# A change to a kernel

A Trainium2 kernel in raw Bass. Each change is traced through the code before it is run; then its result is given, and at the end why.

## The inputs

From the reference program:

~~~python
kernel_name = 'mk_seq_postln_d1_jaxref_r8_88bb48'
~~~

The reference program's inputs, by name, type and shape:

~~~text
L0_attn_X: float32 [8, 256, 256]
L0_attn_ln_g: float32 [256]
L0_attn_ln_b: float32 [256]
L0_attn_Wq: float32 [256, 256]
L0_attn_bq: float32 [256]
L0_attn_Wk: float32 [256, 256]
L0_attn_bk: float32 [256]
L0_attn_Wv: float32 [256, 256]
L0_attn_bv: float32 [256]
L0_attn_Wo: float32 [256, 256]
L0_attn_bo: float32 [256]
L0_ffn_gate_w: float32 [64, 256]
L0_ffn_gate_up_proj: float32 [64, 256, 192]
L0_ffn_down_proj: float32 [64, 96, 256]
L0_ffn_shared_gate_w: float32 [192, 256]
L0_ffn_shared_up_w: float32 [192, 256]
L0_ffn_shared_down_w: float32 [256, 192]
~~~

## The kernel

This version passes the check below. Parts that the changes do not touch are left out, as marked.

~~~python
from contextlib import ExitStack
import numpy as np
import concourse.bass as bass
from concourse import mybir
ALU = mybir.AluOpType
ACT = mybir.ActivationFunctionType
AX = mybir.AxisListType.X
F32 = mybir.dt.float32
BF16 = mybir.dt.bfloat16
U32 = mybir.dt.uint32
P = 128
D = 256
KD = D // P
NB = 8
S = 256
TILES = S // P
NT = NB * TILES
T = NB * S
NH = 16
# ... lines 20 to 22 left out
TOPK = 6
CAP = 64
FI = 96
# ... lines 26 to 31 stand in the diff
STACK = 6 * DH
NEGMAX = 3
MASKED = -1e30
SENT = 2
C_PROB = D
C_SENT = C_PROB + E
C_SLOT = C_SENT + SENT
# ... lines 39 to 44 stand in the diff
RRING = 3
def moe_block_kernel(nc, io):
    with ExitStack() as ctx:
        def sb(name, shape, dt=F32):
            return ctx.enter_context(nc.sbuf_tensor(name, shape, dt))
        def sem(name):
            return ctx.enter_context(nc.semaphore(name))
        def sems(name, n):
            return [sem(f"{name}{i}") for i in range(n)]
        def dram(name, shape, dt=F32):
            return nc.dram_tensor(name, shape, dt, kind="Internal").ap()
# ... lines 56 to 67 stand in the diff
        wq = sb("wq", [P, KD, D])
        wk = sb("wk", [P, KD, D])
        wv = sb("wv", [P, KD, D])
        wo = sb("wo", [P, NH // 4, D])
# ... lines 72 to 77 left out
        bias3 = sb("bias3", [3, 2, D], BF16)
        x_all = sb("x_all", [P, NT, D])
# ... lines 80 to 87 left out
        qs = sb("qs", [STACK + NEGMAX, 2, NH, S], BF16)
        ks = sb("ks", [STACK + NEGMAX, 2, NH, S], BF16)
# ... lines 90 to 94 left out
        probs = sb("probs", [P, 2, 3 * 512])
        rowsum = sb("rowsum", [P, S])
        rinv = sb("rinv", [P, S])
        oT = sb("oT", [P, NH // 4, S])
# ... lines 99 to 103 left out
        row = sb("row", [P, 2, TILES, ROW])
# ... lines 105 to 117 left out
        slot_idx = sb("slot_idx", [P, 2, TILES, 8], U32)
# ... lines 119 to 121 left out
        zeros = sb("zeros", [P, 4 * ROW])
# ... lines 123 to 131 left out
        dest_idx = sb("dest_idx", [P, GRING], U32)
        stats3 = sb("stats3", [P, 2, 6])
        mv3 = sb("mv3", [P, 2, 2])
        ve3 = sb("ve3", [P, 2])
# ... lines 136 to 143 stand in the diff
        result = rest[:]
        weights_flat = wgu[:].rearrange("p n e k i -> p (n e k i)")
        routed = weights_flat[:, 0:RRING * TOPK * D].rearrange("p (c j d) -> p c j d", c=RRING, j=TOPK)
        y = weights_flat[:, RRING * TOPK * D:(RRING * TOPK + 4) * D].rearrange("p (c d) -> p c d", c=4)
        psM = [ctx.enter_context(nc.psum_tensor(f"psM{i}", [P, 512], F32)) for i in range(2)]
        psE = [ctx.enter_context(nc.psum_tensor(f"psE{i}", [P, 512], F32)) for i in range(2)]
        psO = [ctx.enter_context(nc.psum_tensor(f"psO{i}", [P, 512], F32)) for i in range(2)]
        psG = [ctx.enter_context(nc.psum_tensor(f"psG{i}", [P, 512], F32)) for i in range(2)]
        wq_in = sem("wq_in")
        wkv_in = sem("wkv_in")
        weights_in = sem("weights_in")
        small_in = sem("small_in")
        bias3_in = sem("bias3_in")
        filled = sem("filled")
        x_in = sems("x_in", 3)
        consts = sem("consts")
        pool_step = sem("pool_step")
# ... lines 161 to 172 left out
        rest_done = sem("rest_done")
# ... lines 174 to 176 left out
        vs_done = sem("vs_done")
        parts_out = sems("parts_out", 2)
        stack_in = sems("stack_in", 2)
# ... lines 180 to 182 left out
        negmaxT_ps = sem("negmaxT_ps")
        negmaxT_done = sem("negmaxT_done")
# ... lines 185 to 191 stand in the diff
        oT_done = sem("oT_done")
        wo_ps = sem("wo_ps")
# ... lines 194 to 198 left out
        x1_done = sem("x1_done")
# ... lines 200 to 203 left out
        hraw_done = sem("hraw_done")
        route_step = sem("route_step")
# ... lines 206 to 212 stand in the diff
        hT_ps = sem("hT_ps")
# ... lines 214 to 220 stand in the diff
        wexp_in = sems("wexp_in", WRING)
        gT_ps = sem("gT_ps")
# ... lines 223 to 245 left out
        def count(b, per, k):
            it, c = b
            v = per * c + k
            return v if it is None else it * (2 * per) + v
        def count_half(b, per, k):
            it, c = b
            v = per * (c // 2) + k
            return v if it is None else it * per + v
        def wait(eng, s, value):
            if isinstance(value, int) and value <= 0:
                return
            eng.wait_ge(s, value)
        def wait_alone(eng, s, value):
            if isinstance(value, int) and value <= 0:
                return
            eng.wait_ge(s, value)
            if not isinstance(value, int):
                eng.nop(nofuse=True)
        def later(b, n):
            return (b[0], b[1] + n)
        def par(b):
# ... lines 267 to 290 stand in the diff
            with eng.Fori(0, NPAIR // WRING - 2) as it:
                for c in range(WRING, 2 * WRING):
                    step((it, c))
            for c in range(NPAIR - WRING, NPAIR):
                step((None, c))
        def nth(p, per, k):
            it, c = p
            v = per * c + k
            return v if it is None else it * (WRING * per) + v
        def nth_slot(p, ring, per, k):
            it, c = p
# ... lines 302 to 305 left out
        def _(sp):
# ... lines 307 to 323 left out
            def stack(b):
# ... lines 325 to 331 left out
                for m in range(2):
                    heads = slice(HH * m, HH * m + HH)
                    for part, (c0, n) in enumerate(COPIES):
                        sp.dma_start(qs[DH * c0:DH * (c0 + n), par(b), heads, :],
                                     src[m, 0:DH * n]).then_inc(stack_in[par(b)], 16)
                        sp.dma_start(ks[DH * c0:DH * (c0 + n), par(b), heads, :],
                                     src[2 + m, DH * part:DH * (part + 1)].unsqueeze(0).broadcast_to(
                                         (n, DH, HH * S))).then_inc(stack_in[par(b)], 16)
            def negmax_rows(b):
                wait_alone(sp, negmaxT_done, count(b, 1, 1))
# ... lines 342 to 370 stand in the diff
            def load_pair(p):
                c = p[1] % GRING
                wait_alone(sp, eo_low, nth(p, 1, 1 - GRING))
                wait_alone(sp, eo_high, nth(p, 1, 1 - GRING))
                wait_alone(sp, dest_done, nth(p, 1, 1 - GRING))
# ... lines 376 to 407 left out
        def _(pool):
            g = nc.gpsimd
            g.memset(zeros[:], 0.0).then_inc(pool_step, 1)
            g.memset(ident[:], 0.0).then_inc(pool_step, 1)
            g.memset(before[:], 1.0).then_inc(pool_step, 1)
# ... lines 413 to 425 stand in the diff
                   allow_small_or_imprecise_dtypes=True).then_inc(consts, 1)
            for i in range(2):
                g.iota(row[:, i, :, C_DEST:C_DEST + 8], [[TOPK * P, TILES], [1, 8]],
                       base=1 + (i - 2) * TOPK * S, channel_multiplier=TOPK,
# ... lines 430 to 436 stand in the diff
                for e in range(2):
                    pool.dma_start(wgu[:, p, e], gu_rows[p, :, e]).then_inc(wexp_first, 16)
                pool.dma_start(wdn[:, p], dn_rows[p]).then_inc(wexp_first, 16)
            flat = routed_d.rearrange("(p n) d -> p (n d)", p=P)
            blank = 4 * D
            per_part = T * TOPK // P * D
# ... lines 443 to 449 stand in the diff
                wait(pool, ve1_done, count(b, 1, 1))
                g.tensor_tensor(rstd1[:], ve1[:], neg_half[:], ALU.pow).then_inc(rstd1_done, 1)
            def power_mid(b):
                wait_alone(pool, mv2_done, count(b, TILES, TILES))
# ... lines 454 to 494 stand in the diff
                wait_alone(pool, eo_high, nth(p, 1, 1))
                wait_alone(pool, dest_done, nth(p, 1, 1))
                g.indirect_dma_start(out=routed_d, out_offset=bass.IndirectOffsetOnAxis(
                    ap=dest_idx[:, c:c + 1], axis=0), in_=eo[:, c], in_offset=None,
                    bounds_check=T * TOPK - 1, oob_is_err=False).then_inc(eo_out[c], 16)
# ... lines 500 to 508 left out
        def _(act):
# ... lines 510 to 517 left out
            def split_qk(b):
                if b[0] is None and b[1] == 0:
                    act.wait_ge(setup_v, 4)
                before_b = later(b, -1)
                if before_b[0] is not None or before_b[1] >= 0:
                    wait(act, parts_out[par(before_b)], count_half(before_b, 16, 16))
                for i in range(2):
                    wait(act, qk_ps, count(b, 2, i + 1))
                    for m in range(2):
                        s.activation(parts[:, 2 * i + m, 0], psG[1 - i][:, m * S:(m + 1) * S], ACT.Identity,
                                     bias=cols[:, 4 + 2 * i + m:5 + 2 * i + m]).then_inc(part1_done, 1)
                    wait(act, rest_done, count(b, 4, 2 * i + 2))
                    s.copy(parts[:, 2 * i:2 * i + 2, 1], rest[:, 2 * i:2 * i + 2]).then_inc(part2_done, 1)
            def values(b):
                wait(act, v_ps, count(b, 1, 1))
# ... lines 533 to 540 stand in the diff
                        wait(act, pv_ps, count(b, 4, max(grp - 1, 0)))
                    s.activation(probs[:, grp % 2, 512 * j:512 * (j + 1)], psE[u % 2][:],
                                 ACT.Exp).then_inc(exp_done, 1)
            def negmax_out(b):
                wait(act, negmaxT_ps, count(b, 1, 1))
                prev = later(b, -1)
                if prev[0] is not None or prev[1] >= 0:
                    wait(act, negmax_in[par(prev)], count_half(prev, 48, 48))
                s.copy(negmaxT[:], psG[1][0:3 * NH, 0:S // 2].bitcast(BF16)).then_inc(negmaxT_done, 1)
            def x1T_out(b):
                wait(act, x1T_ps, count(b, 1, 1))
                wait(act, gate_ps, count(b, 2, 0))
                s.copy(x1T[:].rearrange("p k t -> p (k t)"), psG[0][:]).then_inc(x1T_done, 1)
            def gate_out(b):
                for t in range(TILES):
                    wait(act, gate_ps, count(b, 2, t + 1))
                    wait(act, route_step, count(b, ROUTE_STEPS, 0))
# ... lines 558 to 581 stand in the diff
                s.activation(h_gate[:, t], hraw[:, bass.ds(tile_of(b, t), 1), 0:SI].rearrange("p o n -> p (o n)"),
                             ACT.Silu).then_inc(h_silu, 1)
            def shared_T(b, t):
                wait(act, hT_ps, count(b, TILES, t + 1))
                wait(act, sd_ps, count(b, TILES, t - 1))
                s.copy(hT[:, t].rearrange("p c q -> p (c q)"), psM[t][0:FI, 0:2 * P]).then_inc(hT_done, 1)
# ... lines 588 to 622 left out
        def _(dve):
# ... lines 624 to 637 left out
            dve.wait_ge(bias_split, 3)
# ... lines 639 to 645 stand in the diff
            def x_tiles(b, t=None):
# ... lines 647 to 659 stand in the diff
                    v.tensor_scalar(xn[:, t], x_tiles(b, t), mv1[:, t, 0:1], rstd1[:, t:t + 1],
                                    ALU.subtract, ALU.mult).then_inc(xn_done, 1)
            def split_qk(b):
                for i in range(2):
                    for m in range(2):
                        mm = 2 * i + m
                        wait(dve, part1_done, count(b, 4, 2 * i + 2))
                        v.scalar_tensor_tensor(rest[:, mm], psG[1 - i][:, m * S:(m + 1) * S],
                                               cols[:, 4 + mm:5 + mm], parts[:, mm, 0], ALU.add,
                                               ALU.subtract).then_inc(rest_done, 1)
                    wait(dve, part2_done, count(b, 2, i + 1))
                    two = slice(2 * i, 2 * i + 2)
                    v.tensor_tensor(parts[:, two, 2], rest[:, two], parts[:, two, 1],
                                    ALU.subtract).then_inc(part3_done, 1)
            def maxima(b, lo, hi):
                for u in range(lo, hi):
                    wait(dve, peak_ps, count(b, 12, u + 1))
                    if u < 4:
                        out, src = negmax[:, 0, 4 * u:4 * u + 4], psM[u % 2][:].rearrange("p (h k) -> p h k", h=4)
                    else:
                        w = u - 4
                        out, src = negmax[:, 1, 2 * w:2 * w + 2], psM[u % 2][:].rearrange("p (h k) -> p h k", h=2)
                    v.tensor_reduce(out, src, AX, ALU.max, negate=True).then_inc(peak_read, 1)
# ... lines 683 to 704 left out
            def norm_mid(b):
                wait(dve, wo_ps, count(b, 1, 1))
                v.tensor_tensor(z[:], psG[0][:].rearrange("p (t d) -> p t d", t=TILES), x_tiles(b),
                                ALU.add).then_inc(z_done, 1)
# ... lines 709 to 712 left out
                for t in range(TILES):
# ... lines 714 to 727 stand in the diff
                    wait_alone(dve, route_step, count(b, ROUTE_STEPS, done[0]))
# ... lines 729 to 734 stand in the diff
                                      ALU.subtract))
                wait(dve, lexp_done, count(b, 1, 1))
                chained(v.reduce_sum(lsum[:], lexp[:], AX))
                chained(v.reciprocal(linv[:], lsum[:]))
                chained(v.tensor_tensor(r[:, :, C_PROB:C_PROB + E], lexp[:],
                                        linv[:].unsqueeze(2).broadcast_to((P, TILES, E)), ALU.mult))
                loose(v.max(top8[:, 0], r[:, 0, C_PROB:C_SENT + SENT]))
                chained(v.max(top8[:, 1], r[:, 1, C_PROB:C_SENT + SENT]))
                loose(v.match_replace(left[:, 0], top8[:, 0], r[:, 0, C_PROB:C_SENT + SENT], -1.0))
# ... lines 744 to 749 stand in the diff
                v.tensor_tensor(slot[:], rank, slot_base[:], ALU.add).then_inc(rank_read, 1)
                wait_alone(dve, rank_read, count(b, 1, 2))
                loose(v.tensor_tensor(earlier[:, 0], earlier[:, 1], chosen[:, 1], ALU.add))
                chained(v.tensor_tensor(slot[:], slot[:], kept[:], ALU.mult))
                loose(v.max(r[:, 0, C_SLOT:C_SLOT + 8], slot[:, 0]))
                chained(v.max(r[:, 1, C_SLOT:C_SLOT + 8], slot[:, 1]))
# ... lines 756 to 783 stand in the diff
                v.tensor_tensor(h[:, t], h_gate[:, t],
# ... lines 785 to 794 stand in the diff
                wait_alone(dve, slots_in[c], nth_slot(p, GRING, 16, 16))
                v.tensor_scalar(own_slot[:], own_slot[:], float(P), None, ALU.add).then_inc(dest_step, 1)
                wait_alone(dve, dest_step, nth(p, 3, 1))
                v.scalar_tensor_tensor(match[:], gx[:, c, C_SLOT:C_SLOT + 8], own_slot[:], gx[:, c, C_DEST:C_DEST + 8],
# ... lines 799 to 838 left out
            for n in range(NT):
# ... lines 840 to 845 left out
                v.tensor_tensor(y[:, n % 4], psE[i][:, 0:D], half_sum[:, i], ALU.add).then_inc(y_done, 1)
# ... lines 847 to 852 left out
            shift(NT - 1)
# ... lines 854 to 860 stand in the diff
                wait(pe, hraw_done, count(b, TILES, -2 * TILES))
                for k in range(KD):
                    for t in range(TILES):
                        ins = nc.tensor.transpose(psG[0][:, k * S + t * P:k * S + (t + 1) * P],
                                                  xn[:, t, k * P:(k + 1) * P], ident[:])
                ins.then_inc(xT_ps, 1)
            def project(b):
                if b[0] is None and b[1] == 0:
                    pe.wait_ge(setup_v, 6)
                    pe.wait_ge(wkv_in, 32)
                    pe.wait_ge(bias3_in, 48)
                wait(pe, xnT_done, count(b, KD, KD))
# ... lines 873 to 879 stand in the diff
                        for k in range(KD):
# ... lines 881 to 887 stand in the diff
                           start=k == 0, stop=False)
                    ins = mm(psG[1][:, t * D:(t + 1) * D], ones_bf[0:3, :], bias3[:, 0], start=False, stop=True)
                ins.then_inc(v_ps, 1)
            def peak(b, lo, hi):
                i = par(b)
                if lo == 0:
                    wait(pe, stack_in[i], count_half(b, 16 * 12, 16 * 12))
                for u in range(lo, hi):
                    wait(pe, peak_read, count(b, 12, u - 1))
                    bank = psM[u % 2]
                    if u < 4:
                        for j in range(4):
                            mm(bank[:, j * P:(j + 1) * P], qs[0:STACK, i, 4 * u + j, 0:P],
                               ks[0:STACK, i, 4 * u + j, 0:P], start=j == 0, stop=False, skip_group_check=True)
                        out, mask = bank[:].rearrange("p (h k) -> p h k", h=4), (P, 4, P)
                    else:
                        for j in range(2):
                            mm(bank[:, j * S:(j + 1) * S], qs[0:STACK, i, 2 * (u - 4) + j, P:S],
                               ks[0:STACK, i, 2 * (u - 4) + j, :], start=j == 0, stop=False,
                               skip_group_check=True)
# ... lines 908 to 918 stand in the diff
                ins.then_inc(negmaxT_ps, 1)
            def scores(b, u):
                i = par(b)
                grp, j = divmod(u, 3)
                if u == 0:
                    wait(pe, negmax_in[i], count_half(b, 48, 48))
                wait(pe, exp_done, count(b, 12, max(u - 1, 0)))
# ... lines 926 to 939 stand in the diff
                       start=True, stop=False, skip_group_check=True)
                for j in range(4):
                    ins = mm(bank[32 * j:32 * j + 32, P:S], vs[:, i, 1, 4 * grp + j],
# ... lines 943 to 1008 stand in the diff
                wait(pe, h_done, count(b, TILES, t + 1))
                wait(pe, hT_done, count(b, TILES, t - 1))
                for c in range(2):
                    ins = nc.tensor.transpose(psM[t][0:FI, c * P:(c + 1) * P], h[:, t, c * FI:(c + 1) * FI],
                                              ident[:])
                ins.then_inc(hT_ps, 1)
            def shared_down(b, t):
                wait(pe, hT_done, count(b, TILES, t + 1))
                wait(pe, sh_done, count(b, TILES, t - 1))
                for c in range(2):
                    ins = mm(psE[t][:, 0:D], hT[:, t, c], wsd[:, c], start=c == 0, stop=c == 1)
# ... lines 1020 to 1027 left out
            def rows_T(p):
# ... lines 1029 to 1031 left out
                for k in range(KD):
                    ins = nc.tensor.transpose(psG[i][:, k * P:(k + 1) * P], gx[:, c, k * P:(k + 1) * P], ident[:])
# ... lines 1034 to 1111 left out
~~~

## The check

Each version is built for the chip and then run in the instruction-level simulator with its race detector on. The run must end, and the outputs must be finite and agree with the reference within bounds. A version can fail by a data race, a semaphore race, a deadlock, NaN or inf, wrong values, a read of memory that it has not written, or a refusal by the build. The simulator fills memory that was never written with NaN and refuses most reads of bytes that still belong to an earlier tile.

## Change 1, to the kernel above

~~~diff
--- before.py
+++ after.py
@@ -26,6 +26,7 @@
 SI = 2 * FI
 NSLOT = E * CAP
 NPAIR = E // 2
+CLEARS = NSLOT // P // 8
 EPS = 1e-5
 Q_SCALE = DH ** -0.5
 COPIES = ((0, 3), (3, 2), (5, 1))
@@ -39,6 +40,7 @@
 C_DEST = C_SLOT + 8
 ROW = C_DEST + 8
 AWAY = 65536.0
+CHOOSE_STEPS = 11
 ROUTE_STEPS = 18
 WRING = 8
 GRING = 4
@@ -56,12 +58,12 @@
         parts_d = dram("parts_d", (2, 4, 3, P, S), BF16)
         slots_d = dram("slots_d", (NSLOT, ROW))
         routed_d = dram("routed_d", (T * TOPK, D))
-        x1_d = dram("x1_d", (T, D))
         ident = sb("ident", [P, P])
         ident_bf = sb("ident_bf", [P, P], BF16)
         before = sb("before", [P, P], BF16)
         ones_bf = sb("ones_bf", [P, P], BF16)
         upper = sb("upper", [P, P], BF16)
+        lower = sb("lower", [P, P], BF16)
         slot_base = sb("slot_base", [P, TILES, E])
         neg_half = sb("neg_half", [P, TILES])
         own_slot = sb("own_slot", [P, 1])
@@ -136,8 +138,7 @@
         rstd3 = sb("rstd3", [P, 4])
         shift3 = sb("shift3", [P, 2])
         attend_flat = probs[:].rearrange("p a b -> p (a b)")
-        x1_again = attend_flat[:, 0:2 * TILES * D].rearrange("p (i t d) -> p i t d", i=2, t=TILES)
-        gx = attend_flat[:, 2 * TILES * D:2 * TILES * D + GRING * ROW].rearrange("p (c r) -> p c r", c=GRING)
+        gx = attend_flat[:, 0:GRING * ROW].rearrange("p (c r) -> p c r", c=GRING)
         eo = oT[:]
         gxT = z[:].rearrange("p i (k q) -> p i k q", k=KD)
         half_sum = xn[:]
@@ -185,7 +186,6 @@
         negmax_in = sems("negmax_in", 2)
         score_ps = sem("score_ps")
         exp_done = sem("exp_done")
-        masked = sem("masked")
         pv_ps = sem("pv_ps")
         rowsum_done = sem("rowsum_done")
         rinv_done = sem("rinv_done")
@@ -206,7 +206,7 @@
         lexp_done = sem("lexp_done")
         rank_ps = sem("rank_ps")
         rank_read = sem("rank_read")
-        x1_out = sems("x1_out", 2)
+        x1_kept = sem("x1_kept")
         sent = sems("sent", 2)
         h_silu = sem("h_silu")
         h_done = sem("h_done")
@@ -214,7 +214,6 @@
         hT_done = sem("hT_done")
         sd_ps = sem("sd_ps")
         sh_done = sem("sh_done")
-        x1_back = sems("x1_back", 2)
         dest_cols = sem("dest_cols")
         slots_in = sems("slots_in", GRING)
         wexp_first = sem("wexp_first")
@@ -267,24 +266,34 @@
             return b[1] % 2
         def tile_of(b, t):
             return count(b, TILES, t)
-        def steps(eng, step):
-            step((None, 0), None, None)
-            step((None, 1), (None, 0), None)
-            with eng.Fori(0, (NB - 2) // 2) as it:
-                for s in range(2):
-                    step((it, 2 + s), (it, 1 + s), (it, s))
-            step(None, (None, NB - 1), (None, NB - 2))
-            step(None, None, (None, NB - 1))
-        def tile_steps(eng, *parts_of_step):
+        def run(eng, step):
+            def at(it, i):
+                step(*[(it, b) if 0 <= b < NB else None for b in (i + 1, i, i - 1, i - 2, i + 2)])
+            for i in range(-1, 2):
+                at(None, i)
+            with eng.Fori(0, 2) as it:
+                for i in range(2, 4):
+                    at(it, i)
+            for i in range(NB - 2, NB + 2):
+                at(None, i)
+        def tile_steps(eng, first, second):
+            def ahead(b, t):
+                first(*((b, 1) if t == 0 else (later(b, 1), 0)))
+                second(b, t)
+            first((None, 0), 0)
             for c in range(2):
                 for t in range(TILES):
-                    for f in parts_of_step:
-                        f((None, c), t)
-            with eng.Fori(0, NB // 2 - 1) as it:
+                    ahead((None, c), t)
+            with eng.Fori(0, NB // 2 - 2) as it:
                 for c in (2, 3):
                     for t in range(TILES):
-                        for f in parts_of_step:
-                            f((it, c), t)
+                        ahead((it, c), t)
+            for c in range(NB - 2, NB):
+                for t in range(TILES):
+                    if (c, t) == (NB - 1, TILES - 1):
+                        second((None, c), t)
+                    else:
+                        ahead((None, c), t)
         def pair_steps(eng, step):
             for c in range(WRING):
                 step((None, c))
@@ -342,29 +351,14 @@
                 for c in range(3):
                     sp.dma_start(qs[STACK + c:STACK + c + 1, par(b)],
                                  negmaxT[NH * c:NH * (c + 1), :]).then_inc(negmax_in[par(b)], 16)
-            x1_rows = x1_d.rearrange("(b t p) d -> b p t d", t=TILES, p=P)
-            def keep_x1(b):
-                wait_alone(sp, x1_done, count(b, TILES, TILES))
-                sp.dma_start(x1_rows[bass.ds(count(b, 1, 0), 1)].rearrange("o p t d -> p (o t) d"),
-                             row[:, par(b), :, 0:D]).then_inc(x1_out[par(b)], 16)
-            def step(f, m, a):
+            def step(f, m, a, r, n):
                 if f:
                     stack(f)
                 if m:
                     negmax_rows(m)
-                if a:
-                    keep_x1(a)
-            steps(sp, step)
+            run(sp, step)
             for i in range(2):
-                sp.wait_ge(x1_out[i], 16 * NB // 2)
-            def load_x1(b, t):
-                if t == 0:
-                    wait_alone(sp, sh_done, count(b, TILES, -TILES))
-                    sp.dma_start(x1_again[:, par(b)], x1_rows[bass.ds(count(b, 1, 0), 1)].rearrange(
-                        "o p t d -> p (o t) d")).then_inc(x1_back[par(b)], 16)
-            tile_steps(sp, load_x1)
-            for i in range(2):
-                sp.wait_ge(sent[i], 16 * 6 * TILES * NB // 2)
+                sp.wait_ge(sent[i], 16 * CLEARS + 16 * 6 * TILES * NB // 2)
             slot_rows = slots_d.rearrange("(n p) r -> p n r", p=P)
             gu_rows = io["gate_up"].rearrange("(n e) (k p) i -> n p e k i", e=2, p=P)
             dn_rows = io["down"].rearrange("(n e) i d -> n i e d", e=2)
@@ -413,13 +407,16 @@
             g.memset(upper[:], 0.0).then_inc(pool_step, 1)
             g.memset(neg_half[:], -0.5).then_inc(consts, 1)
             g.memset(ones_bf[:], 1.0).then_inc(consts, 1)
-            pool.wait_ge(pool_step, 4)
+            g.memset(lower[:], 0.0).then_inc(pool_step, 1)
+            pool.wait_ge(pool_step, 5)
             g.affine_select(ident[:], ident[:], [[-1, P]], ALU.not_equal, 1.0, base=0,
                             channel_multiplier=1).then_inc(consts, 1)
             g.affine_select(before[:], before[:], [[1, P]], ALU.is_gt, 0.0, base=0,
                             channel_multiplier=-1).then_inc(consts, 1)
             g.affine_select(upper[:], upper[:], [[-1, P]], ALU.is_ge, MASKED, base=0,
                             channel_multiplier=1).then_inc(consts, 1)
+            g.affine_select(lower[:], lower[:], [[1, P]], ALU.is_ge, MASKED, base=0,
+                            channel_multiplier=-1).then_inc(consts, 1)
             g.iota(slot_base[:], [[0, TILES], [CAP, E]], base=1, channel_multiplier=0,
                    allow_small_or_imprecise_dtypes=True).then_inc(consts, 1)
             g.iota(own_slot[:], [[0, 1]], base=1 - P, channel_multiplier=1,
@@ -430,7 +427,7 @@
                        allow_small_or_imprecise_dtypes=True).then_inc(consts, 1)
             flat = slots_d.rearrange("(p n) r -> p (n r)", p=P)
             for i in range(NSLOT // P // 4):
-                pool.dma_start(flat[:, i * 4 * ROW:(i + 1) * 4 * ROW], zeros[:]).then_inc(filled, 16)
+                pool.dma_start(flat[:, i * 4 * ROW:(i + 1) * 4 * ROW], zeros[:]).then_inc(sent[i % 2], 16)
             gu_rows = io["gate_up"].rearrange("(n e) (k p) i -> n p e k i", e=2, p=P)
             dn_rows = io["down"].rearrange("(n e) i d -> n i e d", e=2)
             for p in range(WRING):
@@ -443,7 +440,7 @@
             for lo in range(0, per_part, 12 * blank):
                 pool.dma_start(flat[:, lo:lo + 12 * blank].rearrange("p (n w) -> p n w", w=blank),
                                zeros[:, 0:blank].unsqueeze(1).broadcast_to((P, 12, blank))).then_inc(filled, 16)
-            fills = NSLOT // P // 4 + per_part // (12 * blank)
+            fills = per_part // (12 * blank)
             def power_in(b):
                 wait_alone(pool, mv1_done, count(b, TILES, TILES))
                 g.tensor_scalar(ve1[:], mv1[:, :, 1], EPS, None, ALU.add).then_inc(ve1_done, 1)
@@ -454,41 +451,34 @@
                 g.tensor_scalar(ve2[:], mv2[:, :, 1], EPS, None, ALU.add).then_inc(ve2_done, 1)
                 wait(pool, ve2_done, count(b, 1, 1))
                 g.tensor_tensor(rstd2[:], ve2[:], neg_half[:], ALU.pow).then_inc(rstd2_done, 1)
-            def mask(b, grp):
-                cols_ = probs[:, grp % 2]
-                wait_alone(pool, exp_done, count(b, 12, 3 * grp + 2))
-                v = cols_[:, 0:1024].rearrange("p (h q) -> p h q", h=4)[:, :, 0:P]
-                g.affine_select(v, v, [[0, 4], [1, P]], ALU.is_ge, 0.0, base=0,
-                                channel_multiplier=-1).then_inc(masked, 1)
-                wait_alone(pool, exp_done, count(b, 12, 3 * grp + 3))
-                v = cols_[:, 1024:1536].rearrange("p (h q) -> p h q", h=4)
-                g.affine_select(v, v, [[0, 4], [1, P]], ALU.is_ge, 0.0, base=0,
-                                channel_multiplier=-1).then_inc(masked, 1)
-            def dispatch(b):
-                wait_alone(pool, sent[par(b)], count_half(b, 16 * 6 * TILES, 0))
-                wait_alone(pool, x1_done, count(b, TILES, TILES))
-                dest = row[:, par(b), :, C_DEST:C_DEST + 8]
-                g.tensor_scalar(dest, dest, float(2 * TOPK * S), None, ALU.add).then_inc(dest_cols, 1)
-                wait_alone(pool, dest_cols, count(b, 1, 1))
-                wait_alone(pool, route_step, count(b, ROUTE_STEPS, ROUTE_STEPS))
-                for t in range(TILES):
-                    for j in range(TOPK):
-                        g.indirect_dma_start(
-                            out=slots_d, out_offset=bass.IndirectOffsetOnAxis(
-                                ap=slot_idx[:, par(b), t, j:j + 1], axis=0),
-                            in_=row[:, par(b), t, :], in_offset=None, bounds_check=NSLOT - 1,
-                            oob_is_err=False).then_inc(sent[par(b)], 16)
-            def step(f, m, a):
-                if f:
-                    power_in(f)
-                if m and m[0] is None and m[1] == 0:
-                    pool.wait_ge(filled, 16 * fills)
-                if a:
-                    for grp in range(4):
-                        mask(a, grp)
+            def dispatch(b, t):
+                if t == 0:
+                    wait_alone(pool, sent[par(b)], count_half(b, 16 * 6 * TILES, 16 * CLEARS))
+                    dest = row[:, par(b), :, C_DEST:C_DEST + 8]
+                    g.tensor_scalar(dest, dest, float(2 * TOPK * S), None, ALU.add).then_inc(dest_cols, 1)
+                    wait_alone(pool, dest_cols, count(b, 1, 1))
+                    wait_alone(pool, x1_done, count(b, TILES, TILES))
+                    wait_alone(pool, route_step, count(b, ROUTE_STEPS, ROUTE_STEPS))
+                for j in range(TOPK):
+                    g.indirect_dma_start(
+                        out=slots_d, out_offset=bass.IndirectOffsetOnAxis(
+                            ap=slot_idx[:, par(b), t, j:j + 1], axis=0),
+                        in_=row[:, par(b), t, :], in_offset=None, bounds_check=NSLOT - 1,
+                        oob_is_err=False).then_inc(sent[par(b)], 16)
+            def step(f, m, a, r, n):
+                if r:
+                    dispatch(r, 0)
+                if a:
                     power_mid(a)
-                    dispatch(a)
-            steps(pool, step)
+                if r:
+                    dispatch(r, 1)
+                if n:
+                    power_in(n)
+            power_in((None, 0))
+            for i in range(2):
+                pool.wait_ge(sent[i], 16 * CLEARS)
+            run(pool, step)
+            pool.wait_ge(filled, 16 * fills)
             def scatter(p):
                 c = p[1] % GRING
                 wait_alone(pool, eo_low, nth(p, 1, 1))
@@ -533,8 +523,8 @@
                 wait(act, pv_ps, count(b, 4, -4))
                 s.copy(vs[:, par(b), :, :, 0:DH],
                        psG[1][:].rearrange("p (t h d) -> p t h d", t=TILES, h=NH)).then_inc(vs_done, 1)
-            def exponents(b):
-                for u in range(12):
+            def exponents(b, lo, hi):
+                for u in range(lo, hi):
                     grp, j = divmod(u, 3)
                     wait(act, score_ps, count(b, 12, u + 1))
                     if j == 0:
@@ -558,24 +548,32 @@
                     s.copy(logits[:, t], psG[1 - t][:, 0:E]).then_inc(logits_done, 1)
                     s.copy(hraw[:, bass.ds(tile_of(b, t), 1)].rearrange("p o n -> p (o n)"),
                            psG[1 - t][:, E:E + 2 * SI]).then_inc(hraw_done, 1)
+            def keep_x1(b):
+                wait(act, x1_done, count(b, TILES, TILES))
+                s.copy(x_all[:, bass.ds(tile_of(b, 0), TILES)], row[:, par(b), :, 0:D]).then_inc(x1_kept, 1)
             def router_exp(b):
                 wait(act, route_step, count(b, ROUTE_STEPS, 2))
                 s.activation(lexp[:], lexp[:], ACT.Exp).then_inc(lexp_done, 1)
-            def step(f, m, a):
+            def step(f, m, a, r, n):
                 if f:
                     transpose_out(f)
-                if a:
-                    exponents(a)
+                if r:
+                    router_exp(r)
                 if f:
                     split_qk(f)
+                if a:
+                    exponents(a, 0, 5)
+                if f:
                     values(f)
+                if a:
+                    exponents(a, 5, 12)
+                    x1T_out(a)
+                    gate_out(a)
                 if m:
                     negmax_out(m)
                 if a:
-                    x1T_out(a)
-                    gate_out(a)
-                    router_exp(a)
-            steps(act, step)
+                    keep_x1(a)
+            run(act, step)
             act.wait_ge(hraw_done, NT)
             def shared(b, t):
                 wait(act, h_done, count(b, TILES, t - 1))
@@ -639,7 +637,7 @@
             v.tensor_tensor(rest_row, rest_row, bias_part[:, 1], ALU.subtract).then_inc(bias_split, 1)
             dve.wait_ge(bias_split, 4)
             v.tensor_copy(bias_part[:, 2], rest_row).then_inc(bias_split, 1)
-            dve.wait_ge(consts, 9)
+            dve.wait_ge(consts, 10)
             v.tensor_copy(ident_bf[:], ident[:]).then_inc(setup_v, 1)
             dve.wait_ge(wq_in, 16)
             v.tensor_scalar(wq[:], wq[:], Q_SCALE, None, ALU.mult).then_inc(setup_v, 1)
@@ -647,13 +645,14 @@
                 if t is None:
                     return x_all[:, bass.ds(tile_of(b, 0), TILES)]
                 return x_all[:, bass.ds(tile_of(b, t), 1)].rearrange("p o d -> p (o d)")
-            def norm_in(b):
+            def stats_in(b):
                 wait(dve, x_in[min(b[1], 2)], 16)
                 for t in range(TILES):
                     v.bn_stats(stats1[:, t], x_tiles(b, t)).then_inc(stats1_done, 1)
                 wait_alone(dve, stats1_done, count(b, TILES, TILES))
                 for t in range(TILES):
                     v.bn_aggr(mv1[:, t], stats1[:, t]).then_inc(mv1_done, 1)
+            def norm_in(b):
                 wait(dve, rstd1_done, count(b, 1, 1))
                 wait(dve, xT_ps, count(b, 1, 0))
                 for t in range(TILES):
@@ -714,14 +713,12 @@
                     v.bn_aggr(mv2[:, t], stats2[:, t]).then_inc(mv2_done, 1)
             def norm_mid_end(b):
                 wait(dve, rstd2_done, count(b, 1, 1))
-                wait(dve, sent[par(b)], count_half(b, 16 * 6 * TILES, 0))
-                wait(dve, x1_out[par(b)], count_half(b, 16, 0))
+                wait(dve, sent[par(b)], count_half(b, 16 * 6 * TILES, 16 * CLEARS))
+                wait(dve, x1_kept, count(b, 1, -1))
                 for t in range(TILES):
                     v.tensor_scalar(row[:, par(b), t, 0:D], z[:, t], mv2[:, t, 0:1], rstd2[:, t:t + 1],
                                     ALU.subtract, ALU.mult).then_inc(x1_done, 1)
-            def route(b):
-                r = row[:, par(b)]
-                done = [0]
+            def route_signals(b, done):
                 def chained(ins):
                     done[0] += 1
                     ins.then_inc(route_step, 1)
@@ -729,6 +726,10 @@
                 def loose(ins):
                     done[0] += 1
                     ins.then_inc(route_step, 1)
+                return chained, loose
+            def choose(b):
+                r = row[:, par(b)]
+                chained, loose = route_signals(b, [0])
                 wait(dve, logits_done, count(b, TILES, TILES))
                 chained(v.reduce_max(lmax[:], logits[:], AX))
                 loose(v.tensor_tensor(lexp[:], logits[:], lmax[:].unsqueeze(2).broadcast_to((P, TILES, E)),
@@ -744,6 +745,9 @@
                 chained(v.match_replace(left[:, 1], top8[:, 1], r[:, 1, C_PROB:C_SENT + SENT], -1.0))
                 chained(v.tensor_scalar(chosen[:], left[:, :, 0:E], 0.0, None, ALU.is_lt))
                 loose(v.tensor_tensor(earlier[:, 1], earlier[:, 0], chosen[:, 0], ALU.add))
+            def place(b):
+                r = row[:, par(b)]
+                chained, loose = route_signals(b, [CHOOSE_STEPS])
                 wait(dve, rank_ps, count(b, 1, 1))
                 rank = psG[1][:, 0:TILES * E].rearrange("p (t e) -> p t e", t=TILES)
                 loose(v.scalar_tensor_tensor(kept[:], rank, float(CAP), chosen[:], ALU.is_lt, ALU.mult))
@@ -756,28 +760,36 @@
                 chained(v.tensor_scalar(away[:], r[:, :, C_SLOT:C_SLOT + 8], 0.0, AWAY, ALU.is_equal, ALU.mult))
                 loose(v.scalar_tensor_tensor(slot_idx[:, par(b)], r[:, :, C_SLOT:C_SLOT + 8], -1.0, away[:],
                                              ALU.add, ALU.add))
-                assert done[0] == ROUTE_STEPS
-            def step(f, m, a):
+            def step(f, m, a, r, n):
                 if f:
                     norm_in(f)
+                if r:
+                    choose(r)
+                if f:
+                    split_qk(f)
+                if r:
+                    place(r)
                 if a:
                     for grp in range(4):
                         normalise(a, grp)
-                if f:
-                    split_qk(f)
                 if m:
                     maxima(m, 0, 6)
                 if a:
                     norm_mid(a)
                 if m:
-                    maxima(m, 6, 12)
+                    maxima(m, 6, 9)
+                if a:
+                    norm_mid_end(a)
+                if m:
+                    maxima(m, 9, 12)
                     negmax_split(m)
-                if a:
-                    norm_mid_end(a)
-                    route(a)
+                if n:
+                    stats_in(n)
+            stats_in((None, 0))
             dve.wait_ge(route_init, 1)
             dve.wait_ge(rank_read, 1)
-            steps(dve, step)
+            run(dve, step)
+            dve.wait_ge(x1_kept, NB)
             def shared(b, t):
                 wait(dve, h_silu, count(b, TILES, t + 1))
                 wait(dve, hT_ps, count(b, TILES, t - 1))
@@ -785,10 +797,8 @@
                                 hraw[:, bass.ds(tile_of(b, t), 1), SI:2 * SI].rearrange("p o n -> p (o n)"),
                                 ALU.mult).then_inc(h_done, 1)
             def shared_out(b, t):
-                if t == 0:
-                    wait(dve, x1_back[par(b)], count_half(b, 16, 16))
                 wait(dve, sd_ps, count(b, TILES, t + 1))
-                v.tensor_tensor(x_tiles(b, t), psE[t][:, 0:D], x1_again[:, par(b), t], ALU.add).then_inc(sh_done, 1)
+                v.tensor_tensor(x_tiles(b, t), psE[t][:, 0:D], x_tiles(b, t), ALU.add).then_inc(sh_done, 1)
             tile_steps(dve, shared, shared_out)
             def destinations(p):
                 c = p[1] % GRING
@@ -854,7 +864,7 @@
         @block.tensor
         def _(pe):
             mm = nc.tensor.matmul
-            pe.wait_ge(consts, 9)
+            pe.wait_ge(consts, 10)
             def transpose_in(b):
                 wait(pe, xn_done, count(b, TILES, TILES))
                 wait(pe, rest_done, count(b, 4, 0))
@@ -873,7 +883,6 @@
                 for i, (w, bank) in enumerate(((wq, psG[1]), (wk, psG[0]))):
                     if i == 0:
                         wait(pe, negmaxT_done, count(b, 1, -1))
-                        wait(pe, rank_read, count(b, 1, -1))
                         if b[0] is None and b[1] == 1:
                             pe.wait_ge(vs_done, 1)
                     for m in range(2):
@@ -881,7 +890,10 @@
                             ins = mm(bank[:, m * S:(m + 1) * S], w[:, k, m * P:(m + 1) * P], xnT[:, k],
                                      start=k == 0, stop=k == KD - 1)
                     ins.then_inc(qk_ps, 1)
+            def values(b, r):
                 wait(pe, rest_done, count(b, 4, 2))
+                if r:
+                    wait(pe, rank_read, count(r, 1, 2))
                 for t in range(TILES):
                     for k in range(KD):
                         mm(psG[1][:, t * D:(t + 1) * D], xnT[:, k, t * P:(t + 1) * P], wv[:, k],
@@ -908,11 +920,12 @@
                         out, mask = bank[:].rearrange("p (h k) -> p h k", h=2)[:, :, P:S], (P, 2, P)
                     mm(out, ident_bf[:], upper[:].unsqueeze(1).broadcast_to(mask), start=False, stop=True,
                        skip_group_check=True).then_inc(peak_ps, 1)
-            def negmax_T(b, f):
+            def negmax_T(b, a, f):
                 wait_alone(pe, negmax_step, count(b, 4, 4))
-                if f:
+                if a:
+                    wait_alone(pe, hraw_done, count(a, TILES, 1))
+                elif f:
                     wait_alone(pe, vs_done, count(f, 1, 1))
-                wait_alone(pe, rank_read, count(b, 1, 0))
                 for t in range(TILES):
                     ins = nc.tensor.transpose(psG[1][0:3 * NH, t * P // 2:(t + 1) * P // 2].bitcast(BF16),
                                               negmax_part[:, t].rearrange("p c h -> p (c h)"), ident_bf[:])
@@ -926,14 +939,16 @@
                 for n in range(2 if j < 2 else 4):
                     h_, width, q0 = (4 * grp + 2 * j + n, S, 0) if j < 2 else (4 * grp + n, P, P)
                     keys = slice(0, P) if j < 2 else slice(P, S)
-                    ins = mm(psE[u % 2][:, n * width:(n + 1) * width], ks[:, i, h_, keys], qs[:, i, h_, q0:S],
-                             start=True, stop=True)
-                ins.then_inc(score_ps, 1)
+                    mm(psE[u % 2][:, n * width:(n + 1) * width], ks[:, i, h_, keys], qs[:, i, h_, q0:S],
+                       start=n == 0, stop=False, skip_group_check=True)
+                out = psE[u % 2][:].rearrange("p (h q) -> p h q", h=2 if j < 2 else 4)[:, :, 0:P]
+                mm(out, ident_bf[:], lower[:].unsqueeze(1).broadcast_to((P, 2 if j < 2 else 4, P)), start=False,
+                   stop=True, skip_group_check=True).then_inc(score_ps, 1)
             def weighted(b, grp):
                 i, bank = par(b), psO[grp % 2]
                 if grp == 0:
                     wait(pe, vs_done, count(b, 1, 1))
-                wait(pe, masked, count(b, 8, 2 * grp + 2))
+                wait(pe, exp_done, count(b, 12, 3 * grp + 3))
                 wait(pe, oT_done, count(b, 4, max(grp - 1, 0)))
                 for j in range(4):
                     mm(bank[32 * j:32 * j + 32, 0:S], vs[:, i, 0, 4 * grp + j], probs[:, grp % 2, j * S:(j + 1) * S],
@@ -943,66 +958,90 @@
                              probs[:, grp % 2, 1024 + j * P:1024 + (j + 1) * P], start=False, stop=True,
                              skip_group_check=True)
                 ins.then_inc(pv_ps, 1)
-            def attend(b):
-                for u in range(12):
-                    scores(b, u)
-                    if u in (4, 7, 10):
-                        weighted(b, (u - 4) // 3)
-                weighted(b, 3)
-            def out_project(b, f):
-                if b[0] is None and b[1] == 0:
-                    pe.wait_ge(weights_in, 16 * 6)
-                wait(pe, oT_done, count(b, 4, 4))
-                if f:
-                    wait(pe, rest_done, count(f, 4, 4))
-                wait(pe, hraw_done, count(b, TILES, 0))
-                for t in range(TILES):
-                    out = psG[0][:, t * D:(t + 1) * D]
-                    for grp in range(4):
-                        mm(out, oT[:, grp, t * P:(t + 1) * P], wo[:, grp], start=grp == 0, stop=False)
-                    ins = mm(out, ones_bf[0:3, :], bias3[:, 1], start=False, stop=True)
-                ins.then_inc(wo_ps, 1)
-            def gate_project(b, m):
+            def out_project(b, f, t):
+                if t == 0:
+                    if b[0] is None and b[1] == 0:
+                        pe.wait_ge(weights_in, 16 * 6)
+                    wait(pe, oT_done, count(b, 4, 4))
+                    if f:
+                        wait(pe, rest_done, count(f, 4, 4))
+                    else:
+                        wait(pe, hraw_done, count(b, TILES, 0))
+                out = psG[0][:, t * D:(t + 1) * D]
+                for grp in range(4):
+                    mm(out, oT[:, grp, t * P:(t + 1) * P], wo[:, grp], start=grp == 0, stop=False)
+                ins = mm(out, ones_bf[0:3, :], bias3[:, 1], start=False, stop=True)
+                if t == TILES - 1:
+                    ins.then_inc(wo_ps, 1)
+            def x1_T(b):
                 wait(pe, x1_done, count(b, TILES, TILES))
                 for k in range(KD):
                     for t in range(TILES):
                         ins = nc.tensor.transpose(psG[0][:, k * S + t * P:k * S + (t + 1) * P],
                                                   row[:, par(b), t, k * P:(k + 1) * P], ident[:])
                 ins.then_inc(x1T_ps, 1)
+            def gate_project(b, f, r):
                 wait(pe, x1T_done, count(b, 1, 1))
-                if m:
-                    wait(pe, negmaxT_done, count(m, 1, 1))
-                wait(pe, rank_read, count(b, 1, 1))
+                if f:
+                    wait(pe, vs_done, count(f, 1, 1))
+                elif r:
+                    wait(pe, rank_read, count(r, 1, 2))
                 for t in range(TILES):
                     for k in range(KD):
                         ins = mm(psG[1 - t][:, 0:E + 2 * SI], x1T[:, k, t * P:(t + 1) * P], wgate[:, k],
                                  start=k == 0, stop=k == KD - 1)
                     ins.then_inc(gate_ps, 1)
-            def rank(b):
-                wait(pe, route_step, count(b, ROUTE_STEPS, 11))
-                wait(pe, hraw_done, count(b, TILES, 1))
+            def rank(b, f):
+                wait(pe, route_step, count(b, ROUTE_STEPS, CHOOSE_STEPS))
+                if f:
+                    wait(pe, rest_done, count(f, 4, 2))
+                else:
+                    wait(pe, negmaxT_done, min(b[1] + 2, NB))
+                    wait(pe, hraw_done, min(TILES * b[1] + 3, TILES * NB))
                 out = psG[1][:, 0:TILES * E]
                 mm(out, before[:], chosen[:].rearrange("p t e -> p (t e)"), start=True, stop=False)
                 mm(out, ones_bf[:], earlier[:].rearrange("p t e -> p (t e)"), start=False,
                    stop=True).then_inc(rank_ps, 1)
-            def step(f, m, a):
+            def step(f, m, a, r, n):
                 if f:
                     transpose_in(f)
-                if a:
-                    attend(a)
+                    project(f)
+                if a:
+                    scores(a, 0)
+                    scores(a, 1)
+                if r:
+                    rank(r, f)
+                if a:
+                    for u in range(2, 5):
+                        scores(a, u)
+                    weighted(a, 0)
                 if f:
-                    project(f)
+                    values(f, r)
+                if a:
+                    for u in range(5, 12):
+                        scores(a, u)
+                        if u in (7, 10):
+                            weighted(a, (u - 4) // 3)
+                    weighted(a, 3)
                 if m:
-                    peak(m, 0, 6)
-                if a:
-                    out_project(a, f)
+                    peak(m, 0, 4)
+                if a:
+                    out_project(a, f, 0)
                 if m:
-                    peak(m, 6, 12)
-                    negmax_T(m, f)
-                if a:
-                    gate_project(a, m)
-                    rank(a)
-            steps(pe, step)
+                    peak(m, 4, 6)
+                if a:
+                    out_project(a, f, 1)
+                if m:
+                    peak(m, 6, 9)
+                if a:
+                    x1_T(a)
+                if m:
+                    peak(m, 9, 12)
+                if a:
+                    gate_project(a, f, r)
+                if m:
+                    negmax_T(m, a, f)
+            run(pe, step)
             pe.wait_ge(peak_read, 12 * NB)
             pe.wait_ge(exp_done, 12 * NB)
             def shared_T(b, t):
~~~

### Trace

1. The hunks in order.
   - Constants: `CLEARS`, `CHOOSE_STEPS = 11`.
   - Memory: `x1_d` and `x1_again` go, bf16 `lower` arrives, `gx` moves to the front of `probs`.
   - Semaphores: `masked`, `x1_out`, `x1_back` go; `x1_kept` arrives.
   - `run` replaces `steps`: five roles f, m, a, r, n. `tile_steps` now runs `first` one tile ahead.
   - SP: no x1 store or reload; `sent` targets gain `16 * CLEARS`.
   - Pool: builds `lower`; the slot clears move to `sent[i % 2]`; `mask` goes; `dispatch` is split by tile.
   - ACT: split `exponents`, new `keep_x1`, moved `router_exp`.
   - DVE: `stats_in` leaves `norm_in`; `route` splits into `choose` and `place`; `shared_out` reads `x_tiles`.
   - PE: `values`, `x1_T`, `gate_project`, `rank`, `negmax_T` and `out_project` get new waits on psG[0] and psG[1]; the causal mask becomes a matmul in psE.

2. Coverage of `run`. Does each block pass once through each role? `at` gives f=i+1, m=i, a=i-1, r=i-2, n=i+2. The static head is i=-1, 0, 1. The loop has i=2, 3 with two trips, each adding two blocks through `it * (2 * per)`, so it stands for i=2 to 5. The tail is i=6 to 9. Thus f covers 0 to 7, m 0 to 7, a 0 (i=1) to 7 (i=8), r 0 (i=2) to 7 (i=9). Block 0's statistics come from the calls before `run`, and n covers 1 to 7. Coverage closes.

3. Slot clears. There are `NSLOT // P // 4` clears, alternating between two semaphores, so each gets `NSLOT // P // 8` = `CLEARS` DMAs when the count is even. Pool waits for `16 * CLEARS` on both before `run`, so no dispatch increment shares a semaphore with an unfinished clear. Later waits carry the same offset, and block 2 asks for one block's 16*6*2 = 192 more. That agrees.

4. The mask as a matmul. `lower` is set to 0, and `affine_select` keeps 0 where q - p >= 0 and puts -1e30 elsewhere. Partition p is the key and the column is the query, so the causal side survives. Only n=0 has `start`, which clears the bank's bits; the Trainium skill's PSUM page says the next matmuls overwrite where the bit is clear and add where it is set. The later heads therefore overwrite their columns, and the mask adds to columns already written. `lower` is the fifth `pool_step` increment, and the wait rises to 5; `consts` waits rise from 9 to 10. `weighted` now waits `exp_done` 3*grp+3, which covers all three thirds. This closes.

5. x1 kept in `x_all`. Who reads the old x before `keep_x1` overwrites it? `norm_mid` reads `x_tiles(b)` into `z`; `norm_mid_end` produces `x1_done` from z's statistics; ACT waits for that. `row[par]` is written again by block b+2 only after `x1_kept` >= b+2. The later shared phase waits `x1_kept` NB on DVE. `tensor_tensor` there has psE as one input and SBUF as the other, one PSUM input, which is legal. This closes.

6. DVE, Pool and ACT through a middle step, i=2 (f=3, m=2, a=1, r=0). Could router work and `split_qk` hold each other? ACT does `transpose_out(3)`, then `router_exp(0)` waits `route_step` 2 from `choose(0)`, which follows `norm_in(3)`. DVE then does `split_qk(3)`, fed by ACT after the exponential. PE `rank(0, f=3)` waits `route_step` 11 and `rest_done` 4*3+2 = 14, both reached before DVE arrives at `place(0)`. `place` needs `rank_ps`, which follows. `values` then waits `rank_read` 2, incremented inside `place`. No cycle here.

7. The later half of the same step: `x1_T(1)` waits `x1_done` 4, made by `norm_mid_end(1)` after `maxima(m, 6, 9)`; PE has issued `peak(m, 6, 9)` already. ACT `gate_out(1)` waits `route_step` 18, which `place(0)` completes. `negmax_T(2, 1, 3)` waits `hraw_done` 2*1+1 = 3, block 1's first tile, and its `gate_project` precedes it on PE. This closes too.

8. The tail, where f is None. In `rank` the other branch is
   `wait(pe, negmaxT_done, min(b[1] + 2, NB))`
   `wait(pe, hraw_done, min(TILES * b[1] + 3, TILES * NB))`.
   First use: i=7, since f = 8 is out of range. There m=7, a=6, r=(None, 5). The first wait is 7: blocks 0 to 6 of `negmax_out`, whose last belongs to step i=6. Reachable.
   The second is min(2*5+3, 16) = 13. Which instruction makes the thirteenth increment? `gate_out` increments `hraw_done` once per tile, two per block: block 0 gives 1 and 2, block 5 gives 11 and 12, block 6 gives 13 and 14. So 13 is block 6, tile 0. Total 16 matches `act.wait_ge(hraw_done, NT)`.

9. Can block 6 tile 0 run before this wait is met? `gate_out(6)` waits `gate_ps` count = 2*6+1 = 13. The only printed increments of `gate_ps` are in `gate_project`, and `gate_project(6)` is called in step i=7 as `gate_project(a, f, r)`. PE order in that step is `scores(6, 0)`, `scores(6, 1)`, `rank(5, None)`, then scores, `weighted`, `out_project`, `x1_T`, and only later `gate_project(6)`. Waits sit in PE's own instruction stream, so PE stops at `rank(5)` before issuing that matmul.
   Is 13 perhaps met by an earlier prefetch? At the end of i=6 the gate blocks done are 0 to 5, hence at most 12. `transpose_in` in step i=6, with f=7, asks 2*7-4 = 10, agreeing with two per block and block 4 done in step 5. So the value is stuck at 12.

10. Consequences elsewhere: DVE waits in `place(5)` for `rank_ps`; ACT stops once two scores are consumed; Pool stops in `dispatch(5, 0)` for `route_step` 108. The circle is PE rank(5) -> hraw_done 13 -> ACT gate_out(6) -> gate_ps 13 -> PE gate_project(6), behind rank(5). It holds under every schedule.

11. Remaining places: `rstd1` is rewritten by `power_in(n)` only after `stats_in(n)`, which follows `norm_in(f)` on DVE; `tile_steps` runs after the hang. No earlier race came out of the traced buffers, though lines left out limit that.

12. Forecast: the run proceeds through i=6 and then stops for ever in i=7, with `hraw_done` at 12 against a wait for 13. This is certain, unlike any possible race, so a deadlock is expected first.

Verdict before the run: it deadlocks (chance of passing: 3 in 100).

### Result

The version deadlocked.

~~~text
DeadlockException: Deadlock detected!
simulate(): machine quiescent with 60 timeline(s) still parked — deadlock:
  core 0 I-110: parked on SemWait { wait: SyncWait { sync_type: semaphore, id: 139, ant_name: Some("score_ps"), wait_mode: sem_ge_imm, wait_value: Some(12), wait_reg: None }, receive_overhead_ns: 0 }
  core 0 I-1388: parked on SemWait { wait: SyncWait { sync_type: semaphore, id: 141, ant_name: Some("pv_ps"), wait_mode: sem_ge_imm, wait_value: Some(4), wait_reg: None }, receive_overhead_ns: 8 }
  core 0 I-2437: parked on SemWait { wait: SyncWait { sync_type: semaphore, id: 141, ant_name: Some("pv_ps"), wait_mode: sem_ge_imm, wait_value: Some(2), wait_reg: None }, receive_overhead_ns: 7 }
[cut]
~~~

## Trying a fix

The immediate pv_ps wait for 4 fits ACT `values(2)`: `count(b, 4, -4)` gives 8 - 4. (DVE's left-out `normalise` likely also waits for 4.) The value 2 is `exponents` at u=9, block 0. At i=1, f=2 and a=0. The new ACT step puts `values(f)` before `exponents(a, 5, 12)`, so only five exponentials run. `weighted(0, 1)` needs exp_done 6, pv_ps stays at 1, and ACT blocks itself. score_ps 12 is likely SP's stack guard. The `pv_ps` guard protects `vs[:, par(b)]`, which `weighted(0)` still reads, so with two `vs` slots and one whole copy `values(f)` must follow all exponentials; loosening the wait alone would race. Steps 8 to 10 found a later circle: `rank` asks for 2*b+3, but psG[1]'s last gate use is block b, tile 0, count 2*b+1.

~~~diff
--- before.py
+++ after.py
@@ -563,9 +563,8 @@
                     split_qk(f)
                 if a:
-                    exponents(a, 0, 5)
+                    exponents(a, 0, 12)
                 if f:
                     values(f)
                 if a:
-                    exponents(a, 5, 12)
                     x1T_out(a)
                     gate_out(a)
@@ -998,5 +997,5 @@
                 else:
                     wait(pe, negmaxT_done, min(b[1] + 2, NB))
-                    wait(pe, hraw_done, min(TILES * b[1] + 3, TILES * NB))
+                    wait(pe, hraw_done, count(b, TILES, 1))
                 out = psG[1][:, 0:TILES * E]
                 mm(out, before[:], chosen[:].rearrange("p t e -> p (t e)"), start=True, stop=False)
~~~

PE can issue `weighted(a, 3)` before anything that needs `vs_done` of f, so pv_ps reaches its target; `gate_project` still waits for the copy before it writes psG[1]. In the tail, `rank` waits for 11, 13 and 15, all reached one step earlier. No count or memory size changes. The risk is a third fault in the new five-role order, or a race resting on left-out waits, which neither deadlock let the run reach. Chance of passing: 82 in 100.

The patched version passed the check.

The run confirms both edits together, though not on a chip; the `rank` hunk was tested by no run alone. The patch cures and gives up the `vs` copy amid the exponentials. A third `vs` slot, with the `pv_ps` wait loosened to match, would break the first circle too, if it fitted in memory and in the loop's body of two blocks; untried here. "The value 2 is `exponents` at u=9" is false: ACT is held earlier; left-out `normalise(0, 1)` is likely, so DVE had not reached 4. "No count" overlooks the tail's waits, where 13, 15 and 16 become 11, 13 and 15.

## Why change 1 failed

The rule is in the code: ACT issues in program order, and a wait holds everything behind it. So no wait may need increments that depend on work queued behind it. Before the change, ACT ran the whole of `exponents(a)` ahead of `values(f)`, so every `weighted` group of the block could finish. A chip would hang too: the circle lies in the kernel's own waits.

The trace in hindsight. The forecast was right, but by a wrong cause. Steps 8 and 9 decided it: `rank(5)` waiting for `hraw_done` 13 in i=7. That arithmetic recounts correctly and, by the code, is a genuine second fault; the run never reached it. The patched version lacks it, since `count(b, TILES, 1)` asks 11 there. Removing either fault alone was not run.

Step 6 is false: "No cycle here." Its own step i=2 has `values(3)` waiting for `pv_ps` 8 ahead of `exponents(1, 5, 12)`; the same circle already closes in i=1. Step 12 is false: "the run proceeds through i=6"; the stop comes in i=1. Step 7's "This closes too" falls with it, as ACT never gets to `gate_out(1)`. Step 1 lists `x1_T` and `out_project` among the functions with new waits. `x1_T` keeps the `x1_done` wait that `gate_project` had, and `out_project` only makes its `hraw_done` wait conditional. Step 5 misstates a wait: `wait(dve, x1_kept, count(b, 1, -1))` makes block b+2 wait for b+1, not b+2; b+1 already covers `keep_x1(b)`, so its conclusion stands.

To carry over. When a change splits a producer's loop around another call on the same engine, evaluate that call's first positive wait and check that the increments it needs do not depend on the half now queued behind it.
